# A change to a kernel

A Trainium2 kernel in raw Bass. Each change is traced through the code before it is run; then its result is given, and at the end why.

## The inputs

From the reference program:

~~~python
kernel_name = 'mk_perceiver_d2_seqx_r8_b15bf7'
~~~

The reference program's inputs, by name, type and shape:

~~~text
x: float32 [1, 64, 128]
ctx_1024: float32 [1, 6272, 128]
L0_xattn_Wq: float32 [128, 128]
L0_xattn_bq: float32 [128]
L0_xattn_Wk: float32 [128, 128]
L0_xattn_bk: float32 [128]
L0_xattn_Wv: float32 [128, 128]
L0_xattn_bv: float32 [128]
L0_xattn_Wo: float32 [128, 128]
L0_xattn_bo: float32 [128]
L0_attn_Wq: float32 [16, 64, 128]
L0_attn_bq: float32 [16, 64]
L0_attn_Wk: float32 [16, 64, 128]
L0_attn_bk: float32 [16, 64]
L0_attn_Wv: float32 [16, 64, 128]
L0_attn_bv: float32 [16, 64]
L0_attn_proj: float32 [1024, 128]
L0_ffn_router_w: float32 [128, 8]
L0_ffn_w1: float32 [8, 128, 128]
L0_ffn_w2: float32 [8, 128, 128]
L0_ffn_shared_gate_up: float32 [128, 256]
L0_ffn_shared_down: float32 [128, 128]
L0_ffn_shared_gate_w: float32 [128, 1]
L1_xattn_Wq: float32 [128, 128]
L1_xattn_bq: float32 [128]
L1_xattn_Wk: float32 [128, 128]
L1_xattn_bk: float32 [128]
L1_xattn_Wv: float32 [128, 128]
L1_xattn_bv: float32 [128]
L1_xattn_Wp: float32 [128, 128]
L1_xattn_bp: float32 [128]
L1_xattn_q_gamma: float32 [8]
L1_xattn_q_beta: float32 [8]
L1_xattn_k_gamma: float32 [8]
L1_xattn_k_beta: float32 [8]
L1_attn_qkv_w: float32 [384, 128]
L1_attn_qkv_b: float32 [384]
L1_attn_proj_w: float32 [128, 128]
L1_attn_proj_b: float32 [128]
L1_ffn_gate_w: float32 [128, 32]
L1_ffn_shared_gate_w: float32 [128, 256]
L1_ffn_shared_up_w: float32 [128, 256]
L1_ffn_shared_down_w: float32 [256, 128]
L1_ffn_routed_gate_w: float32 [32, 128, 256]
L1_ffn_routed_up_w: float32 [32, 128, 256]
L1_ffn_routed_down_w: float32 [32, 256, 128]
~~~

## The kernel

This version passes the check below. Parts that the changes do not touch are left out, as marked.

~~~python
from contextlib import ExitStack
import numpy as np
import concourse.bass as bass
from concourse import mybir
F32 = mybir.dt.float32
F32R = mybir.dt.float32r
U32 = mybir.dt.uint32
ALU = mybir.AluOpType
ACT = mybir.ActivationFunctionType
AX = mybir.AxisListType.X
AX2 = mybir.AxisListType.XY
P = 128
T = 64
D = 128
S = 6272
H = 16
DH = D // H
# ... lines 18 to 23 left out
NB = -(-NT // BT)
# ... lines 25 to 27 left out
SD = 64
NP_ = SH // 2
E0, E1 = 8, 32
# ... lines 31 to 49 left out
MAX_BANKS = (4, 5, 7)
# ... lines 51 to 66 left out
def slots_of_steps():
    out, at = [], EARLY_SLOTS
    for g in range(NG):
        for j in range(len(STEPS_OF_GROUP)):
            if g == NG - 1:
                n = 0
            elif j == len(STEPS_OF_GROUP) - 1:
                n = 5 if g + 1 < NG - 1 else 1
            else:
                n = (4, 5, 5, 4, 4, 4)[j] if g == 0 else (2, 4, 4, 4, 4, 4)[j]
            out.append(list(range(at, at + n)))
            at += n
    assert at == len(SLOTS)
    return out
STEP_SLOTS = slots_of_steps()
READS_OF_LAYER = NB + len(SLOTS)
# ... lines 83 to 91 stand in the diff
def v_schedule(c):
    done = [0, 0, 1, 1, 2, 2] + [2 + min(6, -(-2 * n // 3)) + max(0, 3 * (n - 8) // 4) for n in range(NB)] + [NB]
# ... lines 94 to 102 stand in the diff
    return min(BT, NT - i * BT)
HE_CHUNKS = [(0, 2), (2, 8), (8, 16), (16, 24), (24, E1)]
FIRST = [("wk0", P, D), ("bk0", P, 1)]
EARLY = [("wv0", P, D), ("wq0x3", P, NG * XR), ("bq0x3", XR, NG), ("wo0", P, D)]
LATE = [("wqa", P, SH * SD), ("wka", P, SH * SD), ("wva", P, SH * SD), ("proja", P, NP_ * D),
        ("bqa", P, NP_), ("bka", P, NP_), ("bva", P, SH),
        ("w1", P, (E0 + 2) * F0), ("w2", P, E0 * D), ("sdown0", P, D), ("router0", P, E0 + 1)]
CONST = [("ident", P, P), ("avg", P, P), ("sel", P, 2 * AUG), ("fold", P, T),
         ("headmask", P, H), ("causal", P, T), ("iota", P, E1), ("cos", T, DH), ("sin", T, DH),
         ("qgb", QROWS, 2), ("kgb", P, 2), ("x", T, D)]
ROWS = [("bv0", T, D), ("bo0", T, D), ("bv1", T, D), ("bp1", T, D), ("bproj1", T, D), ("bqkv1", T, 3 * D)]
SMALL1 = [("wv1", P, D), ("wp1", P, D), ("wproj1", P, D), ("gate1", P, E1)]
RAW1 = [("wk1", P, D), ("wq1", P, D), ("cen", P, P), ("bk1", P, 1), ("bq1x3", XR, NG)]
TAIL1 = [("wqkv1", P, 3 * D), ("sgu1", P, 2 * F1), ("sdown1", P, 2 * D)]
PACKS = {"first": FIRST, "early": EARLY, "late": LATE, "const": CONST, "rows": ROWS, "small1": SMALL1, "raw1": RAW1, "tail1": TAIL1}
def words(pack):
# ... lines 119 to 121 left out
def perceiver(nc, ctxT, packs, experts, out):
    with ExitStack() as ctx:
# ... lines 124 to 127 left out
        ps = ctx.enter_context(nc.psum_tensor("ps", [P, 8, 512], F32))
# ... lines 129 to 137 left out
        small1 = sb("small1", [P, words("small1")])
# ... lines 139 to 158 left out
        stat = sb("stat", [P, 4 * 16])
        idx8 = sb("idx8", [P, 8], U32)
        view = {}
        late_at = words("first") + words("early")
        base = {"first": (w0, 0), "early": (w0, words("first")), "late": (w0, late_at), "const": (consts, 0), "rows": (rows, 0),
                "small1": (small1, 0), "raw1": (w0, late_at),
# ... lines 165 to 170 left out
        ident = view["ident"]
# ... lines 172 to 177 left out
        sa_q, sa_k, sa_s = flat[:, 0:1024], flat[:, 1024:1536], flat[:, 1536:2048]
# ... lines 179 to 181 left out
        SL = (E0 + 2) // 2
        f0_sig, f0_h, f0_hT = (flat[:, k * SL * F0:(k + 1) * SL * F0] for k in range(3))
# ... lines 184 to 187 left out
        f1_hT, y2, f1_row = flat[:, 1536:1792], flat[:, 1792:1920], flat[:, 1920:1984]
        def expert(e):
            return arena[:, e * EW:(e + 1) * EW] if e < NEAR else w0[:, (e - NEAR) * EW:(e - NEAR + 1) * EW]
        in_pack = {n: sem("in_" + n) for n in PACKS}
# ... lines 192 to 201 left out
        k_var = sem("k_var")
        k_rstd = sem("k_rstd")
        k_scaled = sem("k_scaled")
        v_proj = sem("v_proj")
        v_set = sem("v_set")
# ... lines 207 to 217 left out
        act_step = sem("act_step")
# ... lines 219 to 227 left out
        def ev(name):
            if name not in once:
                once[name] = sem(name)
            return once[name]
        block = ctx.enter_context(nc.Block())
        def spread(copy, to, w, n, step=XR):
            tv = to[:, 0:n * P].rearrange("k (g s j c) -> k g s j c", g=n, s=2, c=HC)
            wv = w[:, 0:n * step].rearrange("k (g u c) -> k g u c", g=n, c=HC)
            for p in range(2):
                last = copy(tv[:, :, p], wv[:, :, p].unsqueeze(2).to_broadcast([P, n, HR // HC, HC]))
# ... lines 238 to 251 left out
        def _(sp):
            def load(pack):
                t, at = base[pack]
                rmax = max(r for _, r, _ in PACKS[pack])
                sp.dma_start(t[0:rmax, at:at + words(pack)], packs[pack][0:rmax, :]).then_inc(in_pack[pack], 16)
# ... lines 257 to 274 left out
            load("small1")
# ... lines 276 to 284 left out
            sp.wait_ge(v_set, 2 * NB)
# ... lines 286 to 298 left out
        def _(pool):
# ... lines 300 to 310 left out
            pool.wait_ge(in_pack["const"], 16)
            spread(nc.gpsimd.tensor_copy, rowsof, ident, 1).then_inc(ev("spread0"), 1)
            pool.wait_ge(in_pack["early"], 16)
# ... lines 314 to 322 left out
            pool.wait_ge(in_pack["raw1"], 16)
# ... lines 324 to 330 left out
            for c in range(NB):
                a, b = c * CW, c * CW + width(c)
                pool.wait_ge(k_rstd, c + 1)
                nc.gpsimd.tensor_tensor(klo[:, a:b], klo[:, a:b], khi[:, a:b], ALU.mult).then_inc(k_scaled, 1)
                for k, (_, b1) in enumerate(KC):
# ... lines 336 to 340 left out
        def _(act):
            n = [0]
            def link(ins):
                n[0] += 1
                ins.then_inc(act_step, 1)
                act.wait_ge(act_step, n[0])
            act.dma_start(consts[:, :], packs["const"]).then_inc(in_pack["const"], 16)
            nc.scalar.preload_act_table_set("natural_log_exp_and_others")
            def v_out(l, c):
                b = V_ORDER[c] if l else c
                k = tiles(b)
                act.wait_ge(v_proj, l * NB + c + 1)
                nc.scalar.activation(vaug[:, BT * b:BT * b + k, :, 0:DH],
                                     ps[:, v_bank(l, c), 0:k * D].rearrange("p (t h d) -> p t h d", t=k, h=H),
                                     ACT.Copy).then_inc(v_set, 1)
# ... lines 356 to 361 left out
            def keys_until(n):
                for step in range(key_step[0], n):
                    c = step // 2
                    if step % 2 == 0 and c < NB:
                        a, b = c * CW, c * CW + width(c)
                        act.wait_ge(k_proj, NB + c + 1)
                        nc.scalar.activation(klo[:, a:b], ps[:, c % 2, 0:width(c)], ACT.Identity, bias=bk1g[:, 0:1],
                                             scale=view["kgb"][:, 0:1])
                        nc.scalar.activation(khi[:, a:b], ps[:, c % 2, 0:width(c)], ACT.Square,
                                             bias=bk1c[:, 0:1]).then_inc(k_sq, 1)
                    if step % 2 and c >= 1:
                        v = (c - 1) % 2
                        a, b = (c - 1) * CW, (c - 1) * CW + width(c - 1)
                        act.wait_ge(k_var, c)
                        link(nc.scalar.activation(khi[:, a:b], ps[:, 2 + v, 0:b - a], ACT.Ln, bias=eps_col[:, 0:1]))
                        nc.scalar.activation(khi[:, a:b], khi[:, a:b], ACT.Exp, scale=-0.5).then_inc(k_rstd, 1)
                    key_step[0] = step + 1
# ... lines 379 to 383 left out
            def exps(l):
                for g in range(NG):
                    for i in range(NB):
# ... lines 387 to 392 left out
                        nc.scalar.activation(prob[:, B % PROBS, :, 0:w], ps[:, b0:b0 + 2, 0:w],
                                             ACT.Exp, scale=XSCALE).then_inc(exp_done, 1)
# ... lines 395 to 397 left out
            def norm_std(tag):
                act.wait_ge(ln_var, nth(tag))
                link(nc.scalar.activation(lnv[:, 0:1], mv[:, 1:2], ACT.Ln, bias=eps_col[0:T, 0:1]))
                nc.scalar.activation(rstd[:, 0:1], lnv[:, 0:1], ACT.Exp, scale=-0.5).then_inc(ln_std, 1)
            act.wait_ge(ev("eps_set"), 1)
            norm_std("ln0")
            act.wait_ge(in_pack["first"], 16)
            for c in range(-KEYS_AHEAD, NB):
                if c + KEYS_AHEAD < NB:
                    keys0(c + KEYS_AHEAD)
                for v in v_schedule(c):
                    v_out(0, v)
            exps(0)
            act.wait_ge(ev("l1_weights"), 1)
            for s in range(2):
                for k in range(len(KC)):
                    for p in range(2):
# ... lines 415 to 446 stand in the diff
            act.wait_ge(ev("sa1_shifted"), 1)
            nc.scalar.activation(sa_s[:], sa_s[:], ACT.Exp, scale=DH ** -0.5).then_inc(ev("sa1_exp"), 1)
            act.wait_ge(ev("sa1_pT"), 2)
            nc.scalar.activation(sa_pT[0:T, 512:1024], ps[0:T, 5, :], ACT.Copy).then_inc(ev("sa1_pTs"), 1)
            norm_std("ln5")
            nc.scalar.preload_act_table_set("exp_and_others")
            act.wait_ge(ev("top1"), 1)
            nc.scalar.activation(stat[0:T, 8:9], stat[0:T, 0:1], ACT.Tanh, scale=0.5).then_inc(ev("top1_tanh"), 1)
            act.wait_ge(ev("ffn1_shared"), 1)
            nc.scalar.activation(f1_sig[:, 1, :], ps[0:T, 5, 0:F1], ACT.Tanh, scale=0.5).then_inc(ev("shared_tanh"), 1)
            act.wait_ge(ev("top1_score"), 1)
            act.wait_ge(ev("ffn1_gu"), 1)
            nc.scalar.activation(f1_sig[:, 0, :], ps[0:T, 4, 0:F1], ACT.Tanh, scale=stat[0:T, 11:12]).then_inc(ev("ffn1_sig"), 1)
        @block.vector
        def _(dve):
            n = [0]
            def link(ins):
                n[0] += 1
                ins.then_inc(dve_step, 1)
                dve.wait_ge(dve_step, n[0])
            V = nc.vector
            def norm(tag, copies=1):
# ... lines 469 to 472 left out
                V.tensor_scalar(y[:, :], x, mv[:, 0:1], rstd[:, 0:1], ALU.subtract, ALU.mult).then_inc(ln_y, 1)
                dve.wait_ge(ln_ps, nth(tag))
                V.tensor_copy(yT2[:, 0:copies * T].rearrange("p (c t) -> p c t", t=T),
                              ps[:, 7, 0:T].unsqueeze(1).to_broadcast([P, copies, T])).then_inc(ln_yT, 1)
            def row_masks():
                V.tensor_reduce(lowrow[:, 0:1], ident.rearrange("p (s r) -> p s r", s=2)[:, :, LO_Q:LO_Q + HC], AX2, ALU.add, negate=True)
                heads = ident.rearrange("p (r h d) -> p r h d", h=2, d=DH)
                for h in range(HG // 2):
                    last = V.tensor_reduce(hmask[:, h:h + 1], heads[:, :, h, :], AX2, ALU.add)
# ... lines 482 to 484 left out
            def stack_queries(q):
                link(V.tensor_copy(q_b.bitcast(F32R), q))
                link(V.scalar_tensor_tensor(q_a, q_b, lowrow[:, 0:1], q, ALU.mult, ALU.add))
                qv = q_a.rearrange("p (g q) -> p g q", g=NG)
                for h in range(HG // 2):
                    last = V.tensor_scalar(qst[:, :, h * T:(h + 1) * T], qv, hmask[:, h:h + 1], None, ALU.mult)
                last.then_inc(q_ready, 1)
            def max_slot(l, s):
                kind, g, m = SLOTS[s]
                bnk = MAX_BANKS[s % 3]
                dve.wait_ge(max_made, slots_before(l) + s + 1)
                if kind == "shift":
                    for p in range(2):
                        r = HR * p + SHIFT
                        last = V.tensor_copy(qst[r:r + 2, g, :], ps[r:r + 2, bnk, p * P:(p + 1) * P])
# ... lines 500 to 504 left out
                V.reduce_max(mx[:, p, k:k + 1], ps[:, bnk, 0:width(k)], AX).then_inc(max_read, 1)
# ... lines 506 to 517 left out
            def keys_until(n):
                for c in range(key_step[0], min(n, NB)):
                    a, b = c * CW, c * CW + width(c)
                    dve.wait_ge(k_scaled, c + 1)
                    V.tensor_scalar(khi[:, a:b].bitcast(F32R), klo[:, a:b], view["kgb"][:, 1:2], None,
                                    ALU.add).then_inc(k_full, 1)
                    dve.wait_ge(k_full, NB + c + 1)
                    V.scalar_tensor_tensor(klo[:, a:b], klo[:, a:b], view["kgb"][:, 1:2], khi[:, a:b],
                                           ALU.add, ALU.subtract).then_inc(k_split, 1)
                    key_step[0] = c + 1
            def split(c):
                a, b = c * CW, c * CW + width(c)
                dve.wait_ge(k_full, c + 1)
                V.scalar_tensor_tensor(klo[:, a:b], ps[:, c % 2, 0:width(c)], view["bk0"], khi[:, a:b],
                                       ALU.add, ALU.subtract).then_inc(k_split, 1)
            def cross(l):
                G0 = NG * l
                for k in range(NB):
                    if l == 0 and k + KEYS_AHEAD < NB:
                        split(k + KEYS_AHEAD)
                    if l:
                        keys_until(KEYS_DVE["q1"] + k)
# ... lines 540 to 543 left out
                for n, slots in enumerate(STEP_SLOTS):
# ... lines 545 to 547 left out
                    if l == 0 and g == NG - 1 and j == 1:
# ... lines 549 to 551 left out
                        V.tensor_tensor(bk1g[:, :], ps[:, 7, D:D + 1], view["kgb"][:, 0:1], ALU.mult)
                        V.tensor_copy(bq1c[:, :], ps[:, 7, D + 1:D + 1 + NG]).then_inc(ev("l1_wk"), 1)
                        spread(V.tensor_copy, wq1s, ps[:, 7, 2 * D:3 * D], NG, GC).then_inc(ev("l1_weights"), 1)
            def cross_out(l, bv, bo, tag):
                dve.wait_ge(o_ready, NG * (l + 1))
                o = ps[0:T, 6, GQ:GQ + H * AUG].rearrange("p (h a) -> p h a", a=AUG)
                link(V.reciprocal(stat[0:T, 0:H], o[:, :, DH]))
                att = y[:, :].rearrange("p (h a) -> p h a", a=DH)
                link(V.tensor_tensor(att, o[:, :, 0:DH], stat[0:T, 0:H].unsqueeze(2).to_broadcast([T, H, DH]), ALU.mult))
                V.tensor_tensor(y[:, :], y[:, :], bv, ALU.add).then_inc(ev(f"{tag}_att"), 1)
                link(V.tensor_tensor(x, x, bo, ALU.add))
# ... lines 563 to 565 left out
                link(V.tensor_tensor(x, ps[0:T, 6, 128:256], x, ALU.add))
            def shifted_scores(tag):
                s3 = sa_s[:].rearrange("p (j k) -> p j k", k=T)
                scores3 = ps[:, 6, :].rearrange("p (j k) -> p j k", k=T)
                dve.wait_ge(ev(f"{tag}_scores"), 1)
                link(V.tensor_reduce(stat[:, 0:8], scores3, AX, ALU.max))
                V.tensor_tensor(s3, scores3, stat[:, 0:8].unsqueeze(2).to_broadcast([P, 8, T]),
# ... lines 573 to 578 left out
            dve.wait_ge(in_pack["const"], 16)
            norm("ln0")
            row_masks()
            dve.wait_ge(in_pack["first"], 16)
            split(0)
            dve.wait_ge(in_pack["early"], 16)
# ... lines 585 to 589 left out
            dve.wait_ge(in_pack["rows"], 16)
            cross_out(0, view["bv0"], view["bo0"], "x0")
            norm("ln1")
            dve.wait_ge(ev("qbd_zero"), 1)
            dve.wait_ge(ev("sa0_q"), 1)
            q3 = sa_q[:].rearrange("p (j c) -> p j c", j=NP_)
            for hh in range(2):
                r = slice(64 * hh, 64 * hh + 64)
                V.tensor_tensor(q3[r, :, r], ps[r, 4, :].rearrange("p (j q) -> p j q", q=T),
                                view["bqa"][r].unsqueeze(2).to_broadcast([64, NP_, T]), ALU.add)
            V.tensor_tensor(sa_k[:].rearrange("p (j q) -> p j q", q=T), ps[:, 5, :].rearrange("p (j q) -> p j q", q=T),
                            view["bka"].unsqueeze(2).to_broadcast([P, NP_, T]), ALU.add).then_inc(ev("sa0_qk"), 1)
            shifted_scores("sa0")
            keys_until(KEYS_DVE["qk"])
            s3 = sa_s[:].rearrange("p (j k) -> p j k", k=T)
            dve.wait_ge(ev("sa0_exp"), 1)
            link(V.tensor_reduce(stat[:, 8:16], s3, AX, ALU.add))
# ... lines 607 to 612 stand in the diff
            dve.wait_ge(ev("sa0_z"), 1)
            V.tensor_tensor(sa_k[:].rearrange("p (h q) -> p h q", h=SH), ps[:, 6, :].rearrange("p (h q) -> p h q", h=SH),
                            view["bva"].unsqueeze(2).to_broadcast([P, SH, T // 2]), ALU.add).then_inc(ev("sa0_zT"), 1)
            keys_until(KEYS_DVE["x2"])
            dve.wait_ge(ev("sa0_proj"), 1)
            link(V.scalar_tensor_tensor(x, ps[0:T, 7, 0:D], SD ** -0.5, x, ALU.mult, ALU.add))
            norm("ln2", 2)
            dve.wait_ge(ev("ffn0_logits"), 1)
            lg = stat[:, 16:16 + E0]
            link(V.tensor_copy(lg, ps[:, 6, 0:E0]))
            link(V.max(stat[:, 24:32], lg))
            V.tensor_scalar(stat[:, 8:9], stat[:, 24:25], -1.0, None, ALU.mult).then_inc(ev("ffn0_negmax"), 1)
            link(V.max_index(idx8[:, :], stat[:, 24:32], lg))
            link(V.tensor_copy(stat[:, 32:34], idx8[:, 0:2]))
            link(V.tensor_scalar(stat[:, 40:48], view["iota"][:, 0:E0], stat[:, 32:33], None, ALU.is_equal))
# ... lines 628 to 646 stand in the diff
            V.tensor_tensor(f0_h[0:T, up], hid[0:T, up], f0_sig[0:T, up], ALU.mult)
            link(V.tensor_tensor(f0_h[:, 0:(SL - 1) * F0], hid[:, 0:(SL - 1) * F0], f0_sig[:, 0:(SL - 1) * F0], ALU.mult))
            shared = slice((SL - 2) * F0, (SL - 1) * F0)
            V.tensor_tensor(f0_h[T:P, shared], hid[T:P, up], f0_h[T:P, shared], ALU.mult).then_inc(ev("ffn0_h"), 1)
            keys_until(KEYS_DVE["h"])
            dve.wait_ge(ev("ffn0_hT"), 1)
            V.tensor_copy(f0_hT[:, (SL - 1) * F0:(SL - 1) * F0 + T], ps[:, 6, 64:64 + T])
            V.tensor_copy(f0_hT[:, 0:(SL - 1) * F0], ps[:, 7, :]).then_inc(ev("ffn0_hTs"), 1)
            keys_until(KEYS_DVE["y"])
            dve.wait_ge(ev("ffn0_y"), 1)
            link(V.tensor_tensor(x, ps[0:T, 4, 0:D], x, ALU.add))
            norm("ln3")
            keys_until(KEYS_DVE["x3"])
            dve.wait_ge(ev("q1_ps"), 1)
            qa3 = q_a.rearrange("p (g q) -> p g q", g=NG)
            link(V.tensor_tensor(qa3, ps[:, 6, 0:NG * T].rearrange("p (g q) -> p g q", g=NG),
                                 bq1c[:, :].unsqueeze(2).to_broadcast([P, NG, T]), ALU.add))
            V.tensor_tensor(q_b, q_a, q_a, ALU.mult).then_inc(ev("q1_sq"), 1)
            keys_until(KEYS_DVE["q1"])
            dve.wait_ge(ev("q1_std"), 1)
            link(V.tensor_tensor(q_a, q_a, q_b, ALU.mult))
            link(V.tensor_scalar(q_a, q_a, view["qgb"][:, 0:1], view["qgb"][:, 1:2],
                                 ALU.mult, ALU.add))
# ... lines 670 to 674 left out
            link(V.tensor_tensor(s1_qk, ps[0:T, 4, 0:2 * D], view["bqkv1"][:, 0:2 * D], ALU.add))
            qk = s1_qk.rearrange("p (h a) -> p h a", a=DH)
# ... lines 677 to 679 left out
            V.tensor_tensor(r1, qk, view["cos"].unsqueeze(1).to_broadcast([T, 2 * H, DH]), ALU.mult)
            V.tensor_tensor(r2[:, :, 0:half], qk[:, :, half:DH],
                            view["sin"][:, 0:half].unsqueeze(1).to_broadcast([T, 2 * H, half]), ALU.mult)
            link(V.tensor_tensor(r2[:, :, half:DH], qk[:, :, 0:half],
                                 view["sin"][:, half:DH].unsqueeze(1).to_broadcast([T, 2 * H, half]), ALU.mult))
            V.tensor_tensor(s1_r[:, 0:2 * D], s1_r[:, 0:2 * D], s1_r[:, 2 * D:4 * D], ALU.add).then_inc(ev("sa1_rope"), 1)
            link(V.tensor_tensor(x, x, view["bproj1"], ALU.add))
            dve.wait_ge(ev("sa1_qkT"), 1)
            V.tensor_copy(attT[:, :], ps[:, 7, 0:T])
            for hh in range(2):
                V.tensor_tensor(sa_q[:, hh * 512:(hh + 1) * 512].rearrange("p (h k) -> p h k", k=T),
                                ps[:, 7, T:2 * T].unsqueeze(1).to_broadcast([P, H // 2, T]),
                                view["headmask"][:, hh * H // 2:(hh + 1) * H // 2].unsqueeze(2).to_broadcast([P, H // 2, T]),
                                ALU.mult).then_inc(ev("sa1_qk"), 1)
            V.memset(s1_v[:, :, DH], 1.0)
            dve.wait_ge(ev("sa1_vps"), 1)
            V.tensor_tensor(s1_v[:, :, 0:DH], ps[0:T, 5, 0:D].rearrange("p (h a) -> p h a", a=DH),
                            view["bqkv1"][:, 2 * D:3 * D].rearrange("p (h a) -> p h a", a=DH),
                            ALU.add).then_inc(ev("sa1_vs"), 1)
# ... lines 699 to 702 left out
            link(V.reciprocal(stat[:, 0:8], o[:, :, DH]))
            y4 = y[:, :].rearrange("p (j u a) -> p j u a", u=2, a=DH)
            for u in range(2):
                r = slice(64 * u, 64 * u + 64)
                last = V.tensor_tensor(y4[:, :, u, :], o[r, :, 0:DH], stat[r, 0:8].unsqueeze(2).to_broadcast([T, 8, DH]), ALU.mult)
# ... lines 708 to 711 left out
            link(V.tensor_tensor(x, ps[0:T, 6, 128:256], x, ALU.add))
            norm("ln5")
            dve.wait_ge(ev("ffn1_logits"), 1)
            lg = stat[0:T, 16:16 + E1]
            link(V.tensor_copy(lg, ps[0:T, 6, 0:E1]))
            V.max(stat[0:T, 0:8], lg).then_inc(ev("top1"), 1)
            dve.wait_ge(ev("top1"), 1)
            link(V.max_index(idx8[0:T, :], stat[0:T, 0:8], lg))
            V.tensor_copy(stat[0:T, 9:10], idx8[0:T, 0:1]).then_inc(ev("top1_index"), 1)
            dve.wait_ge(ev("index_row"), 1)
            link(V.tensor_copy(f1_row, ps[:, 7, 0:T]))
            for e in range(E1):
                V.scalar_tensor_tensor(f1_x[:, e, :], f1_row, view["iota"][:, e:e + 1], yT[:, :],
                                       ALU.is_equal, ALU.mult).then_inc(ev("ffn1_x"), 1)
            dve.wait_ge(ev("top1_tanh"), 1)
            link(V.tensor_scalar(stat[0:T, 10:11], stat[0:T, 8:9], 0.5, 0.5, ALU.mult, ALU.add))
            V.tensor_scalar(stat[0:T, 11:12], stat[0:T, 10:11], 0.5, None, ALU.mult).then_inc(ev("top1_score"), 1)
            link(V.tensor_tensor(stat[0:T, 12:13], stat[0:T, 10:11], stat[0:T, 10:11], ALU.mult))
            dve.wait_ge(ev("shared_tanh"), 1)
            V.tensor_copy(f1_u[:, 1, :], ps[T:P, 5, 0:F1])
            link(V.tensor_scalar(f1_sig[:, 1, :], f1_sig[:, 1, :], 0.5, 0.5, ALU.mult, ALU.add))
            link(V.tensor_tensor(f1_h[:, 1, :], ps[0:T, 5, 0:F1], f1_sig[:, 1, :], ALU.mult))
            V.tensor_tensor(f1_h[:, 1, :], f1_h[:, 1, :], f1_u[:, 1, :], ALU.mult).then_inc(ev("shared_h"), 1)
            EC = 8
            for c in range(E1 // EC):
                es = slice(c * EC, (c + 1) * EC)
                V.tensor_tensor(f1_mask[:, es, :], f1_row.unsqueeze(1).to_broadcast([P, EC, T]),
                                view["iota"][:, es].unsqueeze(2).to_broadcast([P, EC, T]), ALU.is_equal)
# ... lines 740 to 742 left out
            link(V.tensor_scalar(f1_sig[:, 0, :], f1_sig[:, 0, :], 0.5, 0.5, ALU.mult, ALU.add))
            link(V.scalar_tensor_tensor(f1_h[:, 0, :], ps[0:T, 4, 0:F1], stat[0:T, 12:13], f1_sig[:, 0, :],
                                        ALU.mult, ALU.mult))
            V.tensor_tensor(f1_h[:, 0, :], f1_h[:, 0, :], f1_u[:, 0, :], ALU.mult).then_inc(ev("ffn1_h"), 1)
# ... lines 747 to 750 left out
            for a, b in HE_CHUNKS:
                for k in range(2):
                    last = V.tensor_tensor(f1_he[k][:, a:b, :], f1_mask[:, a:b, :],
                                           f1_hT[:, k * T:(k + 1) * T].unsqueeze(1).to_broadcast([P, b - a, T]), ALU.mult)
                last.then_inc(ev("ffn1_he"), 1)
            dve.wait_ge(ev("ffn1_d"), 1)
            V.tensor_copy(y2, ps[:, 5, 0:D]).then_inc(ev("ffn1_ds"), 1)
            dve.wait_ge(ev("ffn1_out"), 1)
            V.tensor_tensor(x, ps[0:T, 4, 0:D], x, ALU.add).then_inc(ev("out_ready"), 1)
        @block.tensor
        def _(pe):
            mm = nc.tensor.matmul
            def one(out_, lhsT, rhs, start=True, stop=True):
                return mm(out_, lhsT, rhs, start=start, stop=stop, skip_group_check=True)
            key_step = [0]
            def keys_until(n):
                for step in range(key_step[0], n):
                    c = step // 2
                    if step % 2 == 0 and c < NB:
                        key_chunk(1, c, wk1c[:, :])
# ... lines 771 to 779 stand in the diff
                pe.wait_ge(ln_yT, nth(tag))
            def key_chunk(l, c, w):
                a, b = c * CW, c * CW + width(c)
                if l == 0:
                    for i in range(len(in_ctx)):
                        if CTX_PIECES[i] <= a < CTX_PIECES[i + 1]:
                            pe.wait_ge(in_ctx[i], 16)
                if c >= 2:
                    pe.wait_ge(k_split if l == 0 else k_sq, c - 1)
                one(ps[:, c % 2, 0:width(c)], w, ctx_sb[:, a:b]).then_inc(k_proj, 1)
            def var_chunk(c):
                a, b = c * CW, c * CW + width(c)
                pe.wait_ge(k_sq, c + 1)
                if c >= 2:
                    pe.wait_ge(k_rstd, c - 1)
                one(ps[:, 2 + c % 2, 0:width(c)], view["avg"], khi[:, a:b]).then_inc(k_var, 1)
            def v_chunk(l, c, w):
                ring = c - 2 if l == 0 else v_ring(c)
                if ring >= 0:
                    pe.wait_ge(v_set, l * NB + ring + 1)
                b = V_ORDER[c] if l else c
                for t in range(tiles(b)):
                    a = (BT * b + t) * P
                    last = one(ps[:, v_bank(l, c), t * D:(t + 1) * D], ctx_sb[:, a:a + P], w)
                last.then_inc(v_proj, 1)
            def stack_there(G, k):
                for j, (b0, b1) in enumerate(pieces(G)):
# ... lines 807 to 809 left out
            def max_scores(G, k, p, bnk):
                a, b = k * CW, k * CW + width(k)
                r = slice(HR * p, HR * (p + 1))
                return one(ps[:, bnk, 0:width(k)], qst[r, G % NG, :], kst[r, G % 2, a:b])
            def max_slot(l, s):
                kind, g, m = SLOTS[s]
                bnk = MAX_BANKS[s % 3]
# ... lines 817 to 821 left out
                if kind == "shift":
                    for p in range(2):
                        r = HR * p + SHIFT
                        last = one(ps[r:r + 2, bnk, p * P:(p + 1) * P], mhl[:, p, :], ident)
                    last.then_inc(max_made, 1)
                else:
                    max_scores(NG * l + g, m // 2, m % 2, bnk).then_inc(max_made, 1)
# ... lines 829 to 838 left out
            def scores(G, i, first=0):
# ... lines 840 to 847 left out
                for p, t in score_order(tiles(i), first):
                    a = (BT * i + t) * P
                    r = slice(HR * p, HR * (p + 1))
                    last = one(ps[:, score_pair(b) + p, t * P:(t + 1) * P], kst[r, G % 2, a:a + P], qst[r, G % NG, :])
                last.then_inc(scores_done, 1)
            def weighted(G, i):
# ... lines 854 to 858 left out
                for p in range(2):
                    for t in range(tiles(i)):
                        h = HG * g + 2 * p
                        last = one(ps[32 * t:32 * t + 2 * AUG, 6, p * P:(p + 1) * P],
# ... lines 863 to 866 left out
            def gather(G):
                g = G % NG
                pe.wait_ge(acc_copied, G + 1)
                for h in range(HG):
                    c = GQ + (HG * g + h) * AUG
                    last = one(ps[0:T, 6, c:c + AUG], avsb[:, h * T:(h + 1) * T],
                               view["sel"][:, (h % 2) * AUG:(h % 2 + 1) * AUG], start=False)
                last.then_inc(o_ready, 1)
            def cross(l):
                G0 = NG * l
                if l == 0:
                    keep_busy(2)
                else:
                    v_chunk(1, NB - 2, view["wv1"])
                for s in range(EARLY_SLOTS):
                    max_slot(l, s)
# ... lines 883 to 890 stand in the diff
                    here = [(G0 + g, i) for i in STEPS_OF_GROUP[j]]
                    left = list(slots)
                    for G, i in here:
                        other = 0
                        if left and SLOTS[left[0]][0] == "max" and (g, j) != (0, 0):
                            other = 1 - SLOTS[left[0]][2] % 2
                            max_slot(l, left.pop(0))
                        if G == NG and i == 1:
# ... lines 899 to 910 stand in the diff
                        pe.wait_ge(in_pack["raw1"], 16)
                        pe.wait_ge(max_read, READS_OF_LAYER)
                        one(ps[:, 7, 0:D], view["wk1"], view["cen"])
                        one(ps[:, 7, D:D + 1], view["cen"], view["bk1"])
                        pe.wait_ge(ev("spread1"), 1)
                        one(ps[:, 7, D + 1:D + 1 + NG], rowsof[0:XR, :],
                            view["bq1x3"])
                        one(ps[:, 7, 2 * D:3 * D], view["wq1"], view["cen"]).then_inc(ev("l1_wkps"), 1)
                    before = here
                if l:
                    keep_busy(2, 7)
                for G, i in before:
                    weighted(G, i)
                if l:
                    keep_busy(1, 7)
                gather(G0 + NG - 1)
            def cross_out(w, tag):
                pe.wait_ge(ev(f"{tag}_att"), 1)
                nc.tensor.transpose(ps[:, 6, 0:T], y[:, :], ident[0:T, 0:T]).then_inc(ev(f"{tag}_attps"), 1)
                pe.wait_ge(ev(f"{tag}_attT"), 1)
                one(ps[0:T, 6, 128:256], attT[:, :], w).then_inc(ev(f"{tag}_proj"), 1)
            def causal_mask(tag):
                pe.wait_ge(ln_var, nth(tag))
                one(ps[:, 6, :], ident, view["causal"].unsqueeze(1).to_broadcast([P, 8, T]), stop=False)
            def turn_probs(tag, ready, steps=(0, 0), busy=0):
                keys_until(steps[0])
                pe.wait_ge(ev(ready), 1)
                for j in range(8):
                    last = nc.tensor.transpose(ps[0:T, 4 + j // 4, (j % 4) * P:(j % 4 + 1) * P], sa_s[:, j * T:(j + 1) * T], ident)
                    if j % 4 == 3:
                        last.then_inc(ev(f"{tag}_pT"), 1)
                keys_until(steps[1])
                keep_busy(busy)
                pe.wait_ge(ev(f"{tag}_pTs"), 2)
            pe.wait_ge(in_pack["first"], 16)
            key_chunk(0, 0, view["wk0"])
            pe.wait_ge(in_pack["const"], 16)
            yT_of("ln0")
            pe.wait_ge(in_pack["early"], 16)
            pe.wait_ge(zeroed, 1)
            pe.wait_ge(ev("spread0"), 1)
            one(ps[:, 6, 256:256 + NG * T], rowsof[0:XR, :], view["bq0x3"].unsqueeze(2).to_broadcast([XR, NG, T]), stop=False)
            pe.wait_ge(ev("wq0_spread"), 1)
            for g in range(NG):
                last = one(ps[:, 6, 256 + g * T:256 + (g + 1) * T], wq0s[:, g * P:(g + 1) * P], yT[:, :], start=False, stop=(g == NG - 1))
            last.then_inc(ev("q0_ps"), 1)
            for c in range(-KEYS_AHEAD, NB):
# ... lines 958 to 963 left out
                for v in v_schedule(c):
                    v_chunk(0, v, view["wv0"])
            pe.wait_ge(v_set, NB)
            pe.wait_ge(v_ones, 1)
            pe.wait_ge(ones_set, 2 + ONES)
            cross(0)
            pe.wait_ge(ev("l1_weights"), 1)
            keys_until(KEYS_PE["att"])
            cross_out(view["wo0"], "x0")
            keys_until(KEYS_PE["x"])
            causal_mask("ln1")
            yT_of("ln1")
            pe.wait_ge(in_pack["late"], 16)
            for w, bnk in (("wqa", 4), ("wka", 5)):
                for h in range(SH):
# ... lines 979 to 986 stand in the diff
                last = one(ps[:, 6, j * T:(j + 1) * T], sa_q[:, j * P:(j + 1) * P], sa_k[:, j * T:(j + 1) * T],
                           start=False)
            last.then_inc(ev("sa0_scores"), 1)
# ... lines 990 to 997 stand in the diff
                    last = one(ps[64 * u:64 * u + 64, 6, h * (T // 2):(h + 1) * (T // 2)],
                               sa_v[0:T, h * SD:(h + 1) * SD], sa_pT[0:T, q0 + u:q0 + T:2])
# ... lines 1000 to 1006 stand in the diff
                           start=(r == 0), stop=(r == NP_ - 1))
            last.then_inc(ev("sa0_proj"), 1)
            keys_until(KEYS_PE["y2"])
            yT_of("ln2")
            one(ps[:, 6, 0:E0 + 1], yT2[:, :], view["router0"]).then_inc(ev("ffn0_logits"), 1)
            hid = ps[:, 4:6, :].rearrange("p a b -> p (a b)")
            for a, b in ((0, 512), (512, SL * F0)):
# ... lines 1014 to 1021 stand in the diff
            last.then_inc(ev("ffn0_hT"), 1)
            keys_until(KEYS_PE["hTs"])
            pe.wait_ge(ev("ffn0_hTs"), 1)
            for e in range(E0 + 1):
                hh, k = e // SL, e % SL
                last = one(ps[0:T, 4, 0:D], f0_hT[:, k * P + hh * T:k * P + hh * T + T],
                           view["w2"][:, e * D:(e + 1) * D] if e < E0 else view["sdown0"], start=(e == 0), stop=(e == E0))
            last.then_inc(ev("ffn0_y"), 1)
            keys_until(KEYS_PE["y3"])
            yT_of("ln3")
            for g in range(NG):
# ... lines 1033 to 1051 stand in the diff
            keep_busy(4)
            yT_of("ln4")
            pe.wait_ge(in_pack["tail1"], 16)
            one(ps[0:T, 4, 0:2 * D], yT[:, :], view["wqkv1"][:, 0:2 * D]).then_inc(ev("sa1_qkps"), 1)
            one(ps[0:T, 5, 0:D], yT[:, :], view["wqkv1"][:, 2 * D:3 * D]).then_inc(ev("sa1_vps"), 1)
            causal_mask("ln4")
            keep_busy(2)
            pe.wait_ge(ev("sa1_rope"), 1)
            for k in range(2):
                last = nc.tensor.transpose(ps[:, 7, k * T:(k + 1) * T], s1_r[:, k * D:(k + 1) * D], ident[0:T, 0:T])
            last.then_inc(ev("sa1_qkT"), 1)
            keep_busy(2)
            for hh in range(2):
                pe.wait_ge(ev("sa1_qk"), hh + 1)
                last = one(ps[64 * hh:64 * hh + 64, 6, :], attT[:, :], sa_q[:, hh * 512:(hh + 1) * 512], start=False)
            last.then_inc(ev("sa1_scores"), 1)
            keep_busy(6)
            turn_probs("sa1", "sa1_exp", busy=1)
            pe.wait_ge(ev("sa1_vs"), 1)
            for h in range(H):
                hh, j = h // 8, h % 8
                u = 64 * (h % 2)
                last = one(ps[u:u + 64, 7, (h // 2) * AUG:(h // 2 + 1) * AUG], sa_pT[0:T, j * P + hh * T:j * P + hh * T + T],
                           s1_v[:, h, :])
            last.then_inc(ev("sa1_av"), 1)
            keep_busy(1)
            pe.wait_ge(ev("sa1_o"), 1)
            nc.tensor.transpose(ps[:, 6, 0:T], y[:, :], ident[0:T, 0:T]).then_inc(ev("sa1_oT"), 1)
            pe.wait_ge(ev("sa1_oTs"), 1)
            one(ps[0:T, 6, 128:256], attT[:, :], view["wproj1"]).then_inc(ev("sa1_proj"), 1)
            keep_busy(3)
            yT_of("ln5")
            one(ps[0:T, 6, 0:E1], yT[:, :], view["gate1"]).then_inc(ev("ffn1_logits"), 1)
            keep_busy(2)
            pe.wait_ge(ev("top1_index"), 1)
            one(ps[:, 7, 0:T], stat[0:T, 9:10].to_broadcast([T, P]), ident[0:T, 0:T]).then_inc(ev("index_row"), 1)
            for hh in range(2):
                last = one(ps[64 * hh:64 * hh + 64, 5, 0:F1], yT[:, :], view["sgu1"][:, hh * F1:(hh + 1) * F1])
            last.then_inc(ev("ffn1_shared"), 1)
            for e in range(E1):
# ... lines 1092 to 1095 left out
                for hh in range(2):
                    last = one(ps[64 * hh:64 * hh + 64, 4, 0:F1], f1_x[:, e, :], expert(e)[:, hh * F1:(hh + 1) * F1],
# ... lines 1098 to 1100 left out
            for k in range(2):
                last = nc.tensor.transpose(ps[:, 6, P + k * T:P + (k + 1) * T], f1_h[:, 1, k * P:(k + 1) * P], ident[0:T, 0:T])
            last.then_inc(ev("shared_hT"), 1)
            keep_busy(2)
            pe.wait_ge(ev("ffn1_h"), 1)
            for k in range(2):
                last = nc.tensor.transpose(ps[:, 7, P + k * T:P + (k + 1) * T], f1_h[:, 0, k * P:(k + 1) * P], ident[0:T, 0:T])
            last.then_inc(ev("ffn1_hT"), 1)
            pe.wait_ge(ev("shared_hTs"), 1)
            for k in range(2):
                one(ps[64 * k:64 * k + 64, 5, 0:D], f1_hT[:, P + k * T:P + (k + 1) * T], view["sdown1"][:, k * D:(k + 1) * D],
                    start=True, stop=False)
            for e in range(E1):
                for c, (a, b) in enumerate(HE_CHUNKS):
                    if a == e:
                        pe.wait_ge(ev("ffn1_he"), c + 1)
                for k in range(2):
                    last = one(ps[64 * k:64 * k + 64, 5, 0:D], f1_he[k][:, e, :],
# ... lines 1119 to 1121 left out
            one(ps[0:T, 4, 0:D], view["fold"], y2).then_inc(ev("ffn1_out"), 1)
def _constants():
# ... lines 1124 to 1127 left out
    c["ident"] = np.eye(P, dtype=np.float32)
# ... lines 1129 to 1132 left out
    c["sel"] = (r[:, None] == np.arange(2 * AUG)[None, :]).astype(np.float32)
# ... lines 1134 to 1148 left out
def _layout(i):
# ... lines 1150 to 1156 left out
    for n, m in (("wqa", "Wq"), ("wka", "Wk"), ("wva", "Wv")):
        a[n] = i["L0_attn_" + m].reshape(SH * SD, D).T
# ... lines 1159 to 1170 left out
    a["wv1"], a["wp1"] = i["L1_xattn_Wv"].T, i["L1_xattn_Wp"].T
# ... lines 1172 to 1188 left out
    gate = i["L1_ffn_routed_gate_w"].transpose(1, 0, 2)
    up = i["L1_ffn_routed_up_w"].transpose(1, 0, 2)
    down = i["L1_ffn_routed_down_w"].reshape(E1, 2, P, D).transpose(2, 0, 1, 3).reshape(P, E1, 2 * D)
    experts = np.concatenate([gate, up, down], axis=2).reshape(P, E1 * EW)
# ... lines 1193 to 1205 left out
~~~

## The check

Each version is built for the chip and then run in the instruction-level simulator with its race detector on. The run must end, and the outputs must be finite and agree with the reference within bounds. A version can fail by a data race, a semaphore race, a deadlock, NaN or inf, wrong values, a read of memory that it has not written, or a refusal by the build. The simulator fills memory that was never written with NaN and refuses most reads of bytes that still belong to an earlier tile.

## Change 1, to the kernel above

~~~diff
--- before.py
+++ after.py
@@ -83,9 +83,11 @@
 def slots_before(l):
     return l * READS_OF_LAYER + NB
 STEPS = 2 * (NB + 1)
-KEYS_PE = {"att": 1, "x": 3, "q": 5, "probs": 10, "z": 12, "zT": 13, "y2": 16, "h": 18, "hTs": 19, "y3": 22, "sq": 23, "q1": 26}
-KEYS_ACT = {"x": 1, "first_v": 2, "v": 6, "z": 13, "x3": 19, "q1": 22}
-KEYS_DVE = {"qk": 2, "z": 3, "x2": 4, "h": 5, "y": 7, "x3": 8, "q1": 9}
+KEYS_PE = {"att": 1, "x": 3, "q": 6, "probs": 9, "z": 11, "zT": 12, "y2": 14, "h": 17, "hTs": 18, "y3": 21, "sq": 22, "q1": 26}
+KEYS_ACT = {"x": 1, "v": 6, "z": 12, "gate": 14, "x3": 19, "q1": 22}
+KEYS_DVE = {"qk": 1, "probs": 2, "z": 3, "x2": 4, "h": 5, "y": 6, "x3": 7, "q1": 9}
+EARLY_V = (7, 6, 5)
+LATER_V = NB - 2 - len(EARLY_V)
 V_ORDER = list(range(NB - 3)) + [NB - 1, NB - 3, NB - 2]
 def v_ring(n):
     return n - 4 if n < NB - 1 else n - 2
@@ -94,9 +96,9 @@
     at = c + KEYS_AHEAD
     return range(done[at - 1] if at else 0, done[at] if c + 1 < NB else NB)
 def v_bank(l, c):
-    if l and c == 0:
-        return 7
-    return 2 + c % 2 if l == 0 else c % 4 if c < NB - 1 else (c - 2) % 4
+    if l == 0:
+        return 2 + c % 2
+    return EARLY_V[c] if c < len(EARLY_V) else c % 4 if c < NB - 1 else (c - 2) % 4
 def width(c):
     return min(CW, S - c * CW)
 def tiles(i):
@@ -415,32 +417,32 @@
                         act.wait_ge(in_stack[s][k][p], landed(NG - 2 + s, k))
             keys_until(KEYS_ACT["x"])
             norm_std("ln1")
-            keys_until(KEYS_ACT["first_v"])
-            v_out(1, 0)
             keys_until(KEYS_ACT["v"])
+            act.wait_ge(ev("sa0_shifted"), 1)
+            nc.scalar.activation(sa_s[:], sa_s[:], ACT.Exp, scale=SD ** -0.5).then_inc(ev("sa0_exp"), 1)
             act.wait_ge(ev("sa0_v"), 1)
             nc.scalar.activation(sa_v[0:T, :], ps[0:T, 4:6, :].rearrange("p a b -> p (a b)"),
                                  ACT.Copy).then_inc(ev("sa0_vs"), 1)
-            act.wait_ge(ev("sa0_shifted"), 1)
-            nc.scalar.activation(sa_s[:], sa_s[:], ACT.Exp, scale=SD ** -0.5).then_inc(ev("sa0_exp"), 1)
             keys_until(KEYS_ACT["z"])
             norm_std("ln2")
-            nc.scalar.preload_act_table_set("exp_and_others")
+            keys_until(KEYS_ACT["gate"])
             act.wait_ge(ev("ffn0_negmax"), 1)
             nc.scalar.activation(stat[:, 0:E0], ps[:, 6, 0:E0], ACT.Exp, bias=stat[:, 8:9], accum_out=stat[:, 9:10])
-            nc.scalar.activation(stat[:, 10:11], ps[:, 6, E0:E0 + 1], ACT.Tanh, scale=0.5).then_inc(ev("ffn0_exp"), 1)
+            nc.scalar.activation(stat[:, 10:11], ps[:, 6, E0:E0 + 1], ACT.Exp, scale=-1.0).then_inc(ev("ffn0_exp"), 1)
             act.wait_ge(ev("ffn0_hidden"), 1)
             nc.scalar.activation(f0_sig[:], ps[:, 4:6, :].rearrange("p a b -> p (a b)")[:, 0:SL * F0],
-                                 ACT.Tanh, scale=0.5).then_inc(ev("ffn0_sig"), 1)
-            nc.scalar.preload_act_table_set("natural_log_exp_and_others")
+                                 ACT.Exp, scale=-1.0).then_inc(ev("ffn0_sig"), 1)
+            v_out(1, 0)
+            v_out(1, 1)
             keys_until(KEYS_ACT["x3"])
             norm_std("ln3")
             keys_until(KEYS_ACT["q1"])
+            v_out(1, 2)
             act.wait_ge(ev("q1_var"), 1)
             link(nc.scalar.activation(q_b, ps[:, 6, 256:256 + NG * T], ACT.Ln, bias=eps_col[:, 0:1]))
             nc.scalar.activation(q_b, q_b, ACT.Exp, scale=-0.5).then_inc(ev("q1_std"), 1)
             keys_until(STEPS)
-            for c in range(1, NB):
+            for c in range(len(EARLY_V), NB):
                 v_out(1, c)
             exps(1)
             norm_std("ln4")
@@ -607,6 +609,7 @@
             link(V.reciprocal(stat[:, 8:16], stat[:, 8:16]))
             V.tensor_tensor(s3, s3, stat[:, 8:16].unsqueeze(2).to_broadcast([P, 8, T]),
                             ALU.mult).then_inc(ev("sa0_probs"), 1)
+            keys_until(KEYS_DVE["probs"])
             turned("sa0", 0)
             turned("sa0", 1)
             keys_until(KEYS_DVE["z"])
@@ -628,19 +631,21 @@
             link(V.scalar_tensor_tensor(stat[:, 40:48], view["iota"][:, 0:E0], stat[:, 33:34], stat[:, 40:48],
                                         ALU.is_equal, ALU.add))
             dve.wait_ge(ev("ffn0_exp"), 1)
-            link(V.reciprocal(stat[:, 9:10], stat[:, 9:10]))
-            link(V.tensor_scalar(stat[:, 9:10], stat[:, 9:10], 0.5, None, ALU.mult))
+            V.reciprocal(stat[:, 9:10], stat[:, 9:10])
+            link(V.tensor_scalar(stat[:, 10:11], stat[:, 10:11], 1.0, None, ALU.add))
             wt = stat[:, 56:56 + SL]
             V.scalar_tensor_tensor(wt[0:T, :], stat[0:T, 0:SL], stat[0:T, 9:10], stat[0:T, 40:40 + SL],
                                    ALU.mult, ALU.mult)
             V.scalar_tensor_tensor(wt[T:P, 0:E0 - SL], stat[T:P, SL:E0], stat[T:P, 9:10], stat[T:P, 40 + SL:48],
                                    ALU.mult, ALU.mult)
-            link(V.tensor_scalar(wt[T:P, SL - 2:SL - 1], stat[T:P, 10:11], 0.25, 0.25, ALU.mult, ALU.add))
+            link(V.reciprocal(wt[T:P, SL - 2:SL - 1], stat[T:P, 10:11]))
             dve.wait_ge(ev("ffn0_sig"), 1)
+            link(V.tensor_scalar(f0_sig, f0_sig, 1.0, None, ALU.add))
+            link(V.reciprocal(f0_sig, f0_sig))
             for k in range(SL):
                 r = slice(0, P if k < SL - 1 else T)
                 sl = f0_sig[r, k * F0:(k + 1) * F0]
-                last = V.tensor_scalar(sl, sl, wt[r, k:k + 1], wt[r, k:k + 1], ALU.mult, ALU.add)
+                last = V.tensor_scalar(sl, sl, wt[r, k:k + 1], None, ALU.mult)
             link(last)
             hid = ps[:, 4:6, :].rearrange("p a b -> p (a b)")
             up = slice((SL - 1) * F0, SL * F0)
@@ -771,9 +776,9 @@
                     if step % 2 and c >= 1:
                         var_chunk(c - 1)
                     key_step[0] = step + 1
-            def keep_busy(n, bnk=0):
+            def keep_busy(n, bnk=0, w=2 * P):
                 for _ in range(n):
-                    one(ps[:, bnk, 0:2 * P], ident, view["sel"][:, 0:1].to_broadcast([P, 2 * P]))
+                    one(ps[:, bnk, 0:w], ident, view["sel"][:, 0:1].to_broadcast([P, w]))
             def yT_of(tag):
                 pe.wait_ge(ln_y, nth(tag))
                 nc.tensor.transpose(ps[:, 7, 0:T], y[:, :], ident[0:T, 0:T]).then_inc(ln_ps, 1)
@@ -883,8 +888,8 @@
                 if l == 0:
                     keep_busy(1)
                 else:
-                    v_chunk(1, NB - 1, view["wv1"])
-                    pe.wait_ge(v_set, NB + NB - 3)
+                    pe.wait_ge(v_set, NB + NB - 2)
+                    keep_busy(1, 2)
                 before = []
                 for n, slots in enumerate(STEP_SLOTS):
                     g, j = divmod(n, len(STEPS_OF_GROUP))
@@ -899,12 +904,19 @@
                             pe.wait_ge(v_set, 2 * NB)
                         scores(G, i, other)
                     upto = 2 if left and SLOTS[left[0]][0] == "max" else 1
-                    for s in left[:upto]:
+                    for k, s in enumerate(left[:upto]):
                         max_slot(l, s)
+                        if n == 0 and k:
+                            keep_busy(1, 2)
                     for G, i in before:
                         weighted(G, i)
-                    for s in left[upto:]:
+                    for k, s in enumerate(left[upto:]):
                         max_slot(l, s)
+                        if n == 0 and k == 0:
+                            if l:
+                                v_chunk(1, NB - 1, view["wv1"])
+                            else:
+                                keep_busy(1, 2)
                     if j == 1 and g >= 1:
                         gather(G0 + g - 1)
                     if l == 0 and g == NG - 1 and j == 1:
@@ -979,8 +991,6 @@
                     last = one(ps[64 * (h % 2):64 * (h % 2) + 64, bnk, (h // 2) * T:(h // 2 + 1) * T],
                                view[w][:, h * SD:(h + 1) * SD], yT[:, :])
             last.then_inc(ev("sa0_q"), 1)
-            pe.wait_ge(in_pack["small1"], 16)
-            v_chunk(1, 0, view["wv1"])
             keys_until(KEYS_PE["q"])
             pe.wait_ge(ev("sa0_qk"), 1)
             for j in range(NP_):
@@ -990,8 +1000,8 @@
             for k in range(2):
                 last = one(ps[0:T, 4 + k, :], yT[:, :], view["wva"][:, k * 512:(k + 1) * 512])
             last.then_inc(ev("sa0_v"), 1)
+            pe.wait_ge(ev("sa0_vs"), 1)
             turn_probs("sa0", "sa0_probs", (KEYS_PE["probs"], KEYS_PE["z"]))
-            pe.wait_ge(ev("sa0_vs"), 1)
             for h in range(SH):
                 for u in range(2):
                     q0 = (h // 2) * P + (h % 2) * T
@@ -1000,7 +1010,6 @@
             last.then_inc(ev("sa0_z"), 1)
             keys_until(KEYS_PE["zT"])
             pe.wait_ge(ev("sa0_zT"), 1)
-            pe.wait_ge(v_set, NB + 1)
             zT = sa_k[:].rearrange("p (s r) -> p r s", r=NP_)
             for r in range(NP_):
                 last = one(ps[0:T, 7, 0:D], zT[:, r, :], view["proja"][:, r * D:(r + 1) * D],
@@ -1014,8 +1023,13 @@
                 for hh in range(2):
                     last = one(hid[64 * hh:64 * hh + 64, a:b], yT[:, :], view["w1"][:, hh * SL * F0 + a:hh * SL * F0 + b])
             last.then_inc(ev("ffn0_hidden"), 1)
+            pe.wait_ge(in_pack["small1"], 16)
+            v_chunk(1, 0, view["wv1"])
+            pe.wait_ge(ev("ffn0_exp"), 1)
+            v_chunk(1, 1, view["wv1"])
             keys_until(KEYS_PE["h"])
             pe.wait_ge(ev("ffn0_h"), 1)
+            pe.wait_ge(v_set, NB + 2)
             nc.tensor.transpose(ps[:, 6, 64:64 + T], f0_h[0:T, (SL - 1) * F0:SL * F0], ident[0:T, 0:T])
             for k in range(SL - 1):
                 last = nc.tensor.transpose(ps[:, 7, k * P:(k + 1) * P], f0_h[:, k * F0:(k + 1) * F0], ident)
@@ -1033,19 +1047,22 @@
                 last = one(ps[:, 6, g * T:(g + 1) * T], wq1s[:, g * P:(g + 1) * P], yT[:, :])
             last.then_inc(ev("q1_ps"), 1)
             keys_until(KEYS_PE["sq"])
+            v_chunk(1, 2, view["wv1"])
             pe.wait_ge(ev("q1_sq"), 1)
             one(ps[:, 6, 256:256 + NG * T], view["avg"], q_b).then_inc(ev("q1_var"), 1)
             keys_until(KEYS_PE["q1"])
+            keep_busy(2, 7)
+            pe.wait_ge(v_set, NB + len(EARLY_V))
             pe.wait_ge(q_ready, 2)
             for c in range(NB):
                 max_pair(NG, c)
                 if c == 0:
                     keys_until(STEPS)
                     pe.wait_ge(k_sq, NB)
-                if c >= 3:
-                    if c == 4:
-                        pe.wait_ge(k_rstd, NB)
-                    v_chunk(1, c - 2, view["wv1"])
+                if c == 2:
+                    pe.wait_ge(k_rstd, NB)
+                for v in range(LATER_V * c // NB, LATER_V * (c + 1) // NB):
+                    v_chunk(1, len(EARLY_V) + v, view["wv1"])
             cross(1)
             keep_busy(2)
             cross_out(view["wp1"], "x1")
~~~

### Trace

1. The diff, in order.
 - `KEYS_PE`, `KEYS_ACT`, `KEYS_DVE`: new step counts for layer-1 key work (banks 0-3; `k_proj`, `k_sq`, `k_var`, `k_rstd`). New `EARLY_V = (7, 6, 5)` and `LATER_V`.
 - `v_bank`: layer-1 V chunks 0, 1, 2 go to banks 7, 6, 5.
 - Scalar queue: `sa0_exp` moves before the `sa_v` copy; Tanh gates become Exp; `v_out(1, 0..2)` move; the later loop starts at 3.
 - Vector queue: `keys_until(KEYS_DVE["probs"])`; sigmoid from add and reciprocal on `stat` and `f0_sig`.
 - `keep_busy` gains a width.
 - `cross`: wait on `v_set` NB+NB-2, fillers in bank 2, last V chunk moved into step n == 0.
 - Tensor queue: `small1` wait and V chunks 0, 1 move after `ffn0_hidden`; the `sa0_vs` wait moves up; `v_set` NB+1 is dropped, NB+2 added; V chunk 2 goes after "sq"; fillers in bank 7; a new `LATER_V` spread in the `max_pair` loop.

2. Constants. S = 6272 over P = 128 gives 49 tiles. `0:k * D` must fit a 512-column bank, so BT is 4 and NB = 13, matching `KEYS_PE["q1"]: 26`. STEPS = 28 and LATER_V = 13 - 2 - 3 = 8.

3. Do the new key counts deadlock?
 - PE q = 6 issues steps 0-5; ACT v = 6 needs `k_var` 2 at step 5. Met.
 - DVE probs = 2 needs `k_rstd` 2, from ACT step 5. Met before `sa0_exp`.
 - DVE z = 3 needs ACT step 7; PE probs = 9 has issued it. Met.
 - ACT z = 12 needs `k_var` 5 from PE step 11, inside zT = 12, which runs before the `sa0_zT` wait. Met.
 - ACT gate = 14 needs PE step 13, inside y2 = 14.
 - PE h = 17: step 16 waits `k_sq` 7 (ACT step 12), and step 15 waits `k_rstd` 5 (ACT step 11). Met.
 - ACT x3 = 19 needs PE step 18, inside y3 = 21. PE step 20 needs `k_sq` 9 (ACT step 16). Met.
 - ACT q1 = 22 needs PE step 21, inside sq = 22. DVE q1 = 9 needs ACT step 19. No cycle.

4. Self-attention reorder. The copy for `sa0_vs` reads banks 4-5, and `turn_probs` transposes into banks 4-5. `pe.wait_ge(ev("sa0_vs"), 1)` now precedes them. ACT reaches the copy after `sa0_exp`, which needs only `sa0_shifted`; PE has issued `sa0_v` by then. Closed.

5. Are early V chunks in 7, 6, 5 safe?
 - Bank 7: its last reader is the `ln2` copy to `yT2`; `yT_of("ln2")` waits `ln_yT`.
 - Bank 6: the logits are read by Vector before `ffn0_negmax` and by Scalar up to `ffn0_exp`, which PE awaits before `v_chunk(1, 1)`.
 - The later transposes into 6 and 7 follow `pe.wait_ge(v_set, NB + 2)`.
 - Bank 5: `hid` is last read before `ffn0_h`. Chunk 2 comes later, and `v_set` NB+3 is awaited before the max pairs.
 Closed.

6. Gate arithmetic. ACT gives exp(-x); Vector adds 1 and takes the reciprocal, which is sigmoid. The shared weight was 0.25·tanh+0.25, half a sigmoid, and the slice was (tanh+1)·wt, so 0.5 was split between the two; now both are whole sigmoids. The routed weight likewise loses its 0.5. `reciprocal(stat[:, 9:10])` has no link of its own, but the linked `tensor_scalar` on column 10 stands between it and the reader. That link waits on `dve_step` for an instruction issued after the `reciprocal` on the same engine, so the wait covers the `reciprocal` too. Values agree.

7. `cross(1)`. `v_set` NB+11 means chunks 0-10 are evacuated, chunk 10 in bank 2 included, so the filler in bank 2 has no pending reader there. Chunk 12 goes to (12-2)%4 = 2 with ring 10, the same wait. `scores` waits `v_set` 2·NB at i == 1, so chunk 12 must be issued in step 0 before i = 1. STEPS_OF_GROUP is left out; its seven steps for 13 blocks allow a lone first block. Step 0 has 4 slots, `upto` is at most 2, so `left[upto:]` is not empty and chunk 12 is issued. Not decided further.

8. The `max_pair` loop: `range(LATER_V * c // NB, LATER_V * (c + 1) // NB)`.
 - c = 0: range(0, 0), empty. `keys_until(STEPS)` and `k_sq` 13 are here.
 - c = 1: range(8//13, 16//13) = range(0, 1), so chunk 3 is issued.
 - c = 2: range(1, 1), empty; `pe.wait_ge(k_rstd, NB)` is here.
 - c = 6: range(3, 4), chunk 6; c = 12: range(7, 8), chunk 10. Eight in all.
 So chunk 3 is issued before the `k_rstd` wait. Its bank is 3 % 4 = 3, and `v_ring(3)` = -1, so `v_chunk` adds no wait.

9. Who may still use bank 3? `var_chunk(11)` writes bank 2 + 11 % 2 = 3, at PE step 25. Scalar reads it at its step 25 with `ps[:, 2 + v, 0:b - a], ACT.Ln`, and the following Exp brings `k_rstd` to 12. What has PE observed when chunk 3 issues?
 - `var_chunk(12)` waits `k_rstd` 11: the Ln of chunk 10, in bank 2.
 - `k_sq` 13: the Square of chunk 12, Scalar step 24, one step before the Ln of chunk 11.
 - `q_ready` 2 follows `q1_std`, which Scalar issues before `keys_until(STEPS)`, hence before its steps 22-27.
 None reaches the Ln of chunk 11.

10. Could a wait in `max_pair(NG, 1)` order it? Its lines are left out. Vector reads pair k after `keys_until(KEYS_DVE["q1"] + k)`: 9 chunks at k = 0, 10 at k = 1. Reaching chunk 11 takes k = 3, so reads of pairs 0 and 1 do not imply it. A stack piece holding chunk 1 would have to extend to chunk 11 to help, and nothing printed suggests that. The removed form issued chunk 1 to bank 1 at c = 3 and chunk 2 only after `k_rstd` NB at c == 4, so banks 2 and 3 were covered; the new spread is not.

11. Forecast. The first fault met is the TensorE write of V chunk 3 into bank 3, unordered with ScalarE's Ln read of the variance of key chunk 11. The Trainium skill's PSUM page says two engines on one bank and quadrant must be ordered by semaphore and are not arbitrated. The race detector should report it. Wrong values would come only behind it; the step-0 deadlock of step 7 is merely possible.

Verdict before the run: it fails with a data race (chance of passing: 10 in 100).

### Result

The version failed with a data race.

~~~text
PsumBankConflict: PSUM bank conflict (core 0): PE WRITE(ps) and the earlier Activation READ(ps) both use PSUM bank 3, partitions 0-31, and nothing orders them: the earlier instruction is Activation instruction #150 and engine PE is only synchronized with Activation instructions through #149.
Prior Instruction I-912 : ACT Activation wait:S[k_var]>=12 out=[dt.float32@arena_set+11904:[[18816, 128], [1, 512]]] in=[dt.float32@ps_set+1536:[[4096, 128], [1, 512]], dt.float32@eps_col_set:[[1, 128], [1, 1]], 1, 0] func=ActivationFunctionType.Ln  update:S[act_step]++1
Current Instruction I-3472 :  PE Matmult out=[dt.float32@ps_set+1536:[[4096, 128], [1, 128]]] in=[dt.float32@small1_set:[[416, 128], [1, 128]], dt.float32@arena_set+1536:[[18816, 128], [1, 128]]] start_tensor_calc=True stop_tensor_calc=True tile_size=(128, 128) tile_position=(0, 0) 
~~~

## Trying a fix

Step 9 found this fault. `I-3472` is V chunk 3's matmul into bank 3, issued at `c == 1`. `I-912`, Activation #150, is key chunk 11's Ln after `k_var` 12. PE knows only #149. The `k_rstd` wait at `c == 2` must come one iteration earlier.

~~~diff
--- before.py
+++ after.py
@@ -1060,5 +1060,5 @@
                     keys_until(STEPS)
                     pe.wait_ge(k_sq, NB)
-                if c == 2:
+                if c == 1:
                     pe.wait_ge(k_rstd, NB)
                 for v in range(LATER_V * c // NB, LATER_V * (c + 1) // NB):
~~~

The wait for `k_rstd` 13 now precedes V chunk 3, so the Ln reads of key chunks 11 and 12 in banks 3 and 2 are both over. It cannot block: `keys_until(STEPS)` has issued every key matmul at `c == 0`, and Scalar's remaining key steps need nothing later from PE. The remaining risk is a fault later in `cross(1)`, where `STEPS_OF_GROUP` is left out and step 0 gained fillers and V chunk 12. Chance of passing: 86 in 100.

The patched version passed the check.

The run confirms that `k_rstd` 13 before V chunk 3 ends the race and that nothing behind it fails in the simulator; the patched version was not run on a chip. The patch cures the fault. The cause's "must come one iteration earlier" is too strong: `k_rstd` 12 at `c == 1` would cover bank 3. Waiting for 13 also holds V chunk 3 behind key chunk 12's Exp, which bank 3 does not need. No other printed place needs mending.

## Why change 1 failed

The deciding rule is that PSUM is ordered by bank and quadrant, as the check's message and the Trainium skill's PSUM page have it. Before the change, `k_rstd` NB at `c == 4` stood ahead of the first layer-1 V chunk in bank 2 or 3.

That page has a TensorE write colliding with a ScalarE read raise an error and spoil the read, so a chip is exposed whenever the two overlap (not run).

The trace in hindsight. Steps 8 and 9 decided it and hold. Step 7 puts the `v_set` 2·NB wait in `scores`; `cross` makes it, under `if G == NG and i == 1:`, just before `scores(G, i, other)`, which leaves the argument unchanged. Step 10 rested on left-out `max_pair` lines and a guess about the stack piece; the message's count of synchronized instructions settles it, since no hidden wait reached the Ln. Its account of the starting kernel holds. Step 7 left a possible deadlock open because `STEPS_OF_GROUP` is not printed; the patched version keeps the step-0 placement of `v_chunk(1, NB - 1, view["wv1"])` and ended its run, so that doubt is closed.

To carry over. When a change respreads ring writes over a loop that also holds the guarding waits, list the trip and PSUM bank of each write, and check that the waits passed by that trip cover every earlier access by another engine to the quadrants of that bank that the write touches.
